# A change to a kernel

A Trainium2 kernel in Tile. Each change is traced through the code before it is run; then its result is given, and at the end why.

## The inputs

From the reference program:

~~~python
kernel_name = 'mk_adj_resnorm_d2_adj_512_7a4ee6'
def setup_inputs(seed: int = 0):
    np.random.seed(seed)
    _w = jnp.asarray
    def _rec_inputs():
        import jax
        import jax.numpy as jnp
        _gk = jax.random.key(seed)
        x = -0.0002928 + 1 * jax.random.normal(jax.random.fold_in(_gk, 1), (128, 128, 512), jnp.float32)
        _a = jax.random.bernoulli(jax.random.fold_in(_gk, 2), 0.125, (128, 128))
        _af = _a.astype(jnp.float32)
        adj = _af
        return x, adj
    x, adj = _rec_inputs()
    def _L0_gnn_setup():
        import jax, jax.numpy as jnp
        import numpy as np
        B, N, D, H = (4, 2048, 512, 8)
        HD = D // H
        key = jax.random.key(seed)
        ks = jax.random.split(key, 10)
        x = jax.random.normal(ks[0], (B, N, D), dtype=jnp.float32)
        adj = (jax.random.uniform(ks[1], (N, N)) < 0.1).astype(jnp.float32)
        s = 1.0 / np.sqrt(D)
        Wq = jax.random.normal(ks[2], (D, D), dtype=jnp.float32) * s
        Wk = jax.random.normal(ks[3], (D, D), dtype=jnp.float32) * s
        Wv = jax.random.normal(ks[4], (D, D), dtype=jnp.float32) * s
        Wo = jax.random.normal(ks[5], (D, D), dtype=jnp.float32) * s
        bq = jnp.zeros((D,), jnp.float32)
        bk = jnp.zeros((D,), jnp.float32)
        bv = jnp.zeros((D,), jnp.float32)
        bo = jnp.zeros((D,), jnp.float32)
        return {'x': x, 'adj': adj, 'Wq': Wq, 'bq': bq, 'Wk': Wk, 'bk': bk, 'Wv': Wv, 'bv': bv, 'Wo': Wo, 'bo': bo}
    _L0_gnn_all = _L0_gnn_setup()
    _L0_gnn_in = {k: v for k, v in _L0_gnn_all.items() if k in ('Wq', 'bq', 'Wk', 'bk', 'Wv', 'bv', 'Wo', 'bo', )}
    del _L0_gnn_all
    def _L1_gnn_setup():
        import jax, jax.numpy as jnp
        import numpy as np
        ALPHA = 0.2
        key = jax.random.key(seed)
        k0, k1, k2, k3 = jax.random.split(key, 4)
        B, N, C, F = (64, 1024, 512, 512)
        x = jax.random.normal(k0, (B, N, C), dtype=jnp.float32)
        W = jax.random.normal(k1, (C, F), dtype=jnp.float32) * (1.414 / np.sqrt(C + F))
        a = jax.random.normal(k2, (2 * F, 1), dtype=jnp.float32) * (1.414 / np.sqrt(2 * F + 1))
        beta = jnp.ones((1,), dtype=jnp.float32)
        mask = (jax.random.uniform(k3, (N, N)) < 0.3).astype(jnp.float32)
        return {'x': x, 'W': W, 'a': a, 'beta': beta, 'mask': mask}
    _L1_gnn_all = _L1_gnn_setup()
    _L1_gnn_in = {k: v for k, v in _L1_gnn_all.items() if k in ('W', 'a', 'beta', )}
    del _L1_gnn_all
    return {
        "x": x,
        "adj": adj,
        "L0_gnn_Wq": _L0_gnn_in["Wq"],
        "L0_gnn_bq": _L0_gnn_in["bq"],
        "L0_gnn_Wk": _L0_gnn_in["Wk"],
        "L0_gnn_bk": _L0_gnn_in["bk"],
        "L0_gnn_Wv": _L0_gnn_in["Wv"],
        "L0_gnn_bv": _L0_gnn_in["bv"],
        "L0_gnn_Wo": _L0_gnn_in["Wo"],
        "L0_gnn_bo": _L0_gnn_in["bo"],
        "L1_gnn_W": _L1_gnn_in["W"],
        "L1_gnn_a": _L1_gnn_in["a"],
        "L1_gnn_beta": _L1_gnn_in["beta"],
    }
~~~

## The kernel

This version passes the check below.

~~~python
from contextlib import ExitStack
import concourse.bass as bass
import concourse.tile as tile
from concourse import mybir
from concourse.masks import make_identity
from concourse._compat import with_exitstack
F32 = mybir.dt.float32
AF = mybir.ActivationFunctionType
ALU = mybir.AluOpType
AX = mybir.AxisListType
P = 128
Q = 32
EPS = 1e-5
ALPHA = 0.2
NEG = 1000000000.0
STEP = 41.0
@with_exitstack
def gnn_two_layers(
    ctx: ExitStack,
    tc: tile.TileContext,
    x: bass.AP,
    adj: bass.AP,
    wq: bass.AP,
    bq: bass.AP,
    wk: bass.AP,
    bk: bass.AP,
    wv: bass.AP,
    bv: bass.AP,
    wo: bass.AP,
    bo: bass.AP,
    w1: bass.AP,
    a1: bass.AP,
    beta: bass.AP,
    out: bass.AP,
):
    nc = tc.nc
    B, N, D = x.shape
    H = 8
    HD = D // H
    NC = D // P
    HP = H // 2
    G = 2
    NG = B // G
    HF = D // 2
    SCALE = 1.0 / HD**0.5
    assert N == P and NC == 2 * G and HP == NC
    cpool = ctx.enter_context(tc.tile_pool(name="const", bufs=1))
    grp = ctx.enter_context(tc.tile_pool(name="grp", bufs=2))
    wk2 = ctx.enter_context(tc.tile_pool(name="wk2", bufs=2))
    st = ctx.enter_context(tc.tile_pool(name="st", bufs=3))
    ps_mm = ctx.enter_context(tc.tile_pool(name="ps_mm", bufs=4, space=bass.MemoryType.PSUM))
    ps_sc = ctx.enter_context(tc.tile_pool(name="ps_sc", bufs=2, space=bass.MemoryType.PSUM))
    scr = ctx.enter_context(tc.tile_pool(name="scr", bufs=4, space=bass.MemoryType.DRAM))
    def load_blocks(g):
        t = grp.tile([P, G, 4, P], F32, tag="xb", name=f"xblk_{g}", bufs=2)
        for a in range(4):
            nc.sync.dma_start(
                out=t[a * Q : (a + 1) * Q].rearrange("r t b d -> r (t b) d"),
                in_=x[g * G : (g + 1) * G, :, a * P : (a + 1) * P].rearrange(
                    "t (b r) d -> r (t b) d", r=Q
                ),
            )
        return t
    def load_x(b):
        t = wk2.tile([P, D], F32, tag="x", name=f"x_{b}", bufs=4)
        nc.sync.dma_start(out=t, in_=x[b])
        return t
    def turned(name):
        return cpool.tile([P, NC, D], F32, tag=name, name=name)
    def load_turned(t, src, cols):
        for a in range(4):
            nc.sync.dma_start(
                out=t[a * Q : (a + 1) * Q, :, cols],
                in_=src[a * P : (a + 1) * P, cols].rearrange("(m c) f -> c m f", c=Q),
            )
    def broadcast(pool, src, n, name):
        t = pool.tile([P, n], F32, tag=name, name=name)
        nc.scalar.dma_start(out=t, in_=src.rearrange("(o n) -> o n", o=1).broadcast_to([P, n]))
        return t
    def column(src, name):
        t = cpool.tile([P, NC], F32, tag=name, name=name)
        nc.scalar.dma_start(out=t, in_=src.rearrange("(c p) -> p c", p=P))
        return t
    wv_sb, wq_sb, wk_sb = turned("wv_sb"), turned("wq_sb"), turned("wk_sb")
    xblk = {0: load_blocks(0)}
    for half in range(2):
        cols = slice(half * HF, (half + 1) * HF)
        load_turned(wq_sb, wq, cols)
        load_turned(wk_sb, wk, cols)
        if half == 0:
            bq_c = column(bq, "bq_c")
            bk_c = column(bk, "bk_c")
    load_turned(wv_sb, wv, slice(0, D))
    adj_sb = cpool.tile([P, N], F32, tag="adj_sb", name="adj_sb")
    nc.scalar.dma_start(out=adj_sb, in_=adj)
    xblk[1] = load_blocks(1)
    xn = {b: load_x(b) for b in range(G)}
    bo_b = broadcast(cpool, bo, D, "bo_b")
    bv_c = column(bv, "bv_c")
    beta_b = broadcast(cpool, beta, 1, "beta_b")
    a_b = broadcast(grp, a1.rearrange("f o -> (f o)"), 2 * D, "xb0")
    wo_sb = cpool.tile([P, NC, D], F32, tag="wo_sb", name="wo_sb")
    nc.sync.dma_start(out=wo_sb, in_=wo.rearrange("(c p) f -> p c f", p=P))
    w1_sb = cpool.tile([P, NC, D], F32, tag="w1_sb", name="w1_sb")
    nc.sync.dma_start(out=w1_sb, in_=w1.rearrange("(c p) f -> p c f", p=P))
    ident = cpool.tile([P, P], F32, tag="ident", name="ident")
    make_identity(nc, ident)
    mhalf = cpool.tile([P, G], F32, tag="mhalf", name="mhalf")
    nc.gpsimd.memset(mhalf, -0.5)
    amask = cpool.tile([P, N], F32, tag="amask", name="amask")
    nc.vector.tensor_scalar(amask, adj_sb, 1.0, NEG, ALU.subtract, ALU.mult)
    beta_i = cpool.tile([P, P], F32, tag="beta_i", name="beta_i")
    nc.vector.tensor_scalar(beta_i, ident, beta_b, None, ALU.mult)
    wa_row = [cpool.tile([P, D], F32, tag=f"wa_row{j}", name=f"wa_row{j}") for j in range(2)]
    wa_col = cpool.tile([P, 2, NC], F32, tag="wa_col", name="wa_col")
    def wa_columns():
        for j in range(2):
            for c in range(NC):
                t = wk2.tile([P, D], F32, tag="u", name=f"wa_t_{j}_{c}")
                nc.vector.scalar_tensor_tensor(
                    t, w1_sb[:, c, :], 1.0, a_b[:, j * D : (j + 1) * D], ALU.mult, ALU.mult,
                    accum_out=wa_col[:, j, c : c + 1],
                )
    def wa_rows():
        for j in range(2):
            pt = ps_mm.tile([P, NC, P], F32, tag="mm", name=f"pwa_{j}")
            for c in range(NC):
                nc.tensor.transpose(
                    pt[:, c, :], wa_col[:, j, c : c + 1].broadcast_to([P, P]), ident
                )
            mean = st.tile([P, 1], F32, tag="wm", name=f"wa_mean_{j}")
            row = wa_row[j]
            nc.vector.tensor_copy(row, pt.rearrange("p c n -> p (c n)"))
            nc.vector.reduce_sum(mean, row, axis=AX.X)
            nc.vector.tensor_scalar(mean, mean, 1.0 / D, None, ALU.mult)
            nc.vector.tensor_scalar(row, row, mean, None, ALU.subtract)
    xT, qT, kT, pqk, vb, pv = {}, {}, {}, {}, {}, {}
    def turn_x(g, t):
        if t == 0:
            xT[g] = grp.tile([P, NC, G * N], F32, tag="xT", name=f"xT_{g}")
        nc.vector.transpose(
            xT[g][:, :, t * N : (t + 1) * N].rearrange("p m (b r) -> p b m r", r=Q),
            xblk[g][:, t].rearrange("p b (m c) -> p b m c", c=Q),
        )
    def qk_chunk(g, m, w_sb, name):
        if m % 2 == 0:
            pqk[name, m // 2] = ps_mm.tile([P, 2, G * N], F32, tag="mm", name=f"p{name}_{g}_{m}")
        for c in range(NC):
            nc.tensor.matmul(
                pqk[name, m // 2][:, m % 2, :], w_sb[:, c, m * P : (m + 1) * P], xT[g][:, c, :],
                start=(c == 0), stop=(c == NC - 1),
            )
    def qk_evict(g, m, tiles, b_c, name):
        if m == 0:
            tiles[g] = grp.tile([P, NC, G * N], F32, tag=name, name=f"{name}_{g}")
        bias = b_c[:, m : m + 2].rearrange("p (m o) -> p m o", o=1)
        nc.vector.tensor_tensor(
            tiles[g][:, m : m + 2, :], pqk[name, m // 2], bias.broadcast_to([P, 2, G * N]), ALU.add
        )
    def v_product(b):
        g, i = divmod(b, G)
        pv[b] = ps_mm.tile([P, D], F32, tag="mm", name=f"pv_{b}")
        for c in range(NC):
            nc.tensor.matmul(
                pv[b], xT[g][:, c, i * N : (i + 1) * N], wv_sb[:, c, :],
                start=(c == 0), stop=(c == NC - 1),
            )
    def v_evict(b):
        vb[b] = wk2.tile([P, D], F32, tag="v", name=f"v_{b}", bufs=4)
        nc.scalar.copy(vb[b], pv.pop(b))
    psc, s_t, nmax, rsum, rinv, sb, scr_t, ab, xr = {}, {}, {}, {}, {}, {}, {}, {}, {}
    def scores(b):
        g, i = divmod(b, G)
        psc[b] = ps_sc.tile([P, 2, HP, N], F32, tag="sc", name=f"psc_{b}")
        rows = slice(i * N, (i + 1) * N)
        for m in range(HP):
            for j in range(2):
                feats = slice(j * HD, (j + 1) * HD)
                nc.tensor.matmul(
                    psc[b][:, j, m, :], qT[g][feats, m, rows], kT[g][feats, m, rows],
                    start=True, stop=True,
                )
    def mask(b):
        s_t[b] = wk2.tile([P, H, N], F32, tag="s", name=f"s_{b}")
        nc.vector.scalar_tensor_tensor(
            s_t[b], psc.pop(b).rearrange("p j m n -> p (j m) n"), SCALE,
            amask.rearrange("p (o n) -> p o n", o=1).broadcast_to([P, H, N]),
            ALU.mult, ALU.add,
        )
    def row_max(b):
        nmax[b] = st.tile([P, H], F32, tag="nmax", name=f"nmax_{b}")
        nc.vector.tensor_reduce(nmax[b], s_t[b], AX.X, ALU.max, negate=True)
    def exps(b):
        rsum[b] = st.tile([P, H], F32, tag="rsum", name=f"rsum_{b}")
        for h in range(H):
            nc.scalar.activation(
                s_t[b][:, h, :], s_t[b][:, h, :], AF.Exp, bias=nmax[b][:, h : h + 1],
                accum_out=rsum[b][:, h : h + 1],
            )
    def row_inv(b):
        rinv[b] = st.tile([P, H], F32, tag="rinv", name=f"rinv_{b}")
        nc.vector.reciprocal(rinv[b], rsum.pop(b))
    def normalise(b):
        sb[b] = wk2.tile([P, 4, H, Q], F32, tag="sb", name=f"sb_{b}")
        s = s_t.pop(b)
        for h in range(H):
            nc.scalar.mul(
                sb[b][:, :, h, :], s[:, h, :].rearrange("p (b c) -> p b c", c=Q),
                rinv[b][:, h : h + 1],
            )
    def attn_write(b):
        scr_t[b] = scr.tile([P, 4, H * Q], F32, tag="scr", name=f"scr_{b}")
        nc.sync.dma_start(out=scr_t[b], in_=sb.pop(b).rearrange("p b h c -> p b (h c)"))
    def attn_read(b):
        ab[b] = wk2.tile([P, 4, H * Q], F32, tag="ab", name=f"ab_{b}")
        for n in range(4):
            nc.sync.dma_start(
                out=ab[b][n * Q : (n + 1) * Q],
                in_=scr_t[b][:, n, :].rearrange("(a r) e -> r a e", r=Q),
            )
    def residual(b):
        xr[b] = wk2.tile([P, D], F32, tag="xr", name=f"xr_{b}", bufs=4)
        nc.gpsimd.tensor_tensor(xr[b], xn.pop(b), bo_b, ALU.add)
    attnT, po, oT, pw, y, x1, stats, mv, ve, rstd, s12 = ({} for _ in range(11))
    def turn_attn(b, half):
        if half == 0:
            attnT[b] = wk2.tile([P, H, N], F32, tag="attnT", name=f"attnT_{b}")
        rows = slice(2 * half, 2 * half + 2)
        nc.vector.transpose(
            attnT[b].rearrange("p h (a r) -> p a h r", r=Q)[:, rows],
            ab[b].rearrange("p a (h c) -> p a h c", c=Q)[:, rows],
        )
    def attend(b):
        po[b] = ps_mm.tile([P, NC, N], F32, tag="mm", name=f"po_{b}")
        for m in range(HP):
            for j in range(2):
                h = 2 * m + j
                nc.tensor.matmul(
                    po[b][j * HD : (j + 1) * HD, m, :],
                    vb[b][:, h * HD : (h + 1) * HD],
                    attnT[b][:, j * HP + m, :],
                    start=True, stop=True,
                )
    def attend_evict(b):
        oT[b] = wk2.tile([P, NC, N], F32, tag="oT", name=f"oT_{b}")
        nc.vector.tensor_tensor(
            oT[b], po.pop(b),
            bv_c.rearrange("p (m o) -> p m o", o=1).broadcast_to([P, NC, N]), ALU.add,
        )
    def project(b):
        pw[b] = ps_mm.tile([P, D], F32, tag="mm", name=f"pw_{b}")
        for c in range(NC):
            nc.tensor.matmul(
                pw[b], oT[b][:, c, :], wo_sb[:, c, :], start=(c == 0), stop=(c == NC - 1)
            )
    def residual_sum(b):
        y[b] = wk2.tile([P, D], F32, tag="y", name=f"y_{b}")
        nc.vector.tensor_tensor(y[b], pw.pop(b), xr.pop(b), ALU.add)
    def bn_stats(src, b, name):
        stats[b] = st.tile([P, nc.vector.BN_STATS_DIM], F32, tag="stats", name=f"stats_{name}_{b}")
        nc.vector.bn_stats(stats[b], src[b])
    def bn_aggr(b, name):
        g, i = divmod(b, G)
        if i == 0:
            mv[name, g] = st.tile(
                [P, G, nc.vector.BN_AGGR_DIM], F32, tag=f"mv{name}", name=f"mv_{name}_{g}"
            )
        nc.vector.bn_aggr(mv[name, g][:, i, :], stats.pop(b))
    def add_eps(g, name):
        ve[name, g] = st.tile([P, G], F32, tag=f"ve{name}", name=f"ve_{name}_{g}")
        nc.vector.tensor_scalar(ve[name, g], mv[name, g][:, :, 1], EPS, None, ALU.add)
    def inv_std(g, name):
        rstd[name, g] = st.tile([P, G], F32, tag=f"rstd{name}", name=f"rstd_{name}_{g}")
        nc.gpsimd.tensor_tensor(rstd[name, g], ve.pop((name, g)), mhalf, ALU.pow)
    def row_product(b, j):
        g, i = divmod(b, G)
        if i == 0 and j == 0:
            s12[g] = st.tile([P, G, 2], F32, tag="s12", name=f"s12_{g}")
        z = wk2.tile([P, D], F32, tag="u", name=f"ya_{b}_{j}")
        nc.vector.scalar_tensor_tensor(
            z, y[b], 1.0, wa_row[j], ALU.mult, ALU.mult, accum_out=s12[g][:, i, j : j + 1]
        )
    def scale_s(g):
        s = st.tile([P, G, 2], F32, tag="s12n", name=f"s12n_{g}")
        r = rstd["c", g].rearrange("p (i o) -> p i o", o=1).broadcast_to([P, G, 2])
        nc.vector.tensor_tensor(s, s12[g], r, ALU.mult)
        s12[g] = s
    def norm_c(b):
        g, i = divmod(b, G)
        x1[b] = wk2.tile([P, D], F32, tag="x1", name=f"x1_{b}", bufs=4)
        nc.vector.tensor_scalar(
            x1[b], y.pop(b), mv["c", g][:, i, 0:1], rstd["c", g][:, i : i + 1],
            ALU.subtract, ALU.mult,
        )
    pb, ev, ee, emax, esum, einv, att, pat, attT = ({} for _ in range(9))
    def spread_s2(g):
        pb[g] = ps_mm.tile([P, G, N], F32, tag="mm", name=f"pb_{g}")
        for i in range(G):
            nc.tensor.transpose(pb[g][:, i, :], s12[g][:, i, 1:2].broadcast_to([P, P]), ident)
    def edge(g, i):
        if i == 0:
            ev[g] = wk2.tile([P, G, N], F32, tag="ev", name=f"ev_{g}")
        nc.vector.scalar_tensor_tensor(
            ev[g][:, i, :], pb[g][:, i, :], s12[g][:, i, 0:1], adj_sb, ALU.add, ALU.mult
        )
    def leaky(g):
        ee[g] = wk2.tile([P, G, N], F32, tag="ee", name=f"ee_{g}")
        nc.vector.scalar_tensor_tensor(ee[g], ev[g], ALPHA, ev[g], ALU.mult, ALU.max)
    def edge_max(g):
        emax[g] = st.tile([P, G], F32, tag="emax", name=f"emax_{g}")
        nc.vector.tensor_reduce(emax[g], ee[g], AX.X, ALU.max, negate=True)
    def edge_exp(g):
        esum[g] = st.tile([P, G], F32, tag="esum", name=f"esum_{g}")
        for i in range(G):
            nc.scalar.activation(
                ee[g][:, i, :], ee[g][:, i, :], AF.Exp, bias=emax[g][:, i : i + 1],
                accum_out=esum[g][:, i : i + 1],
            )
    def edge_inv(g):
        einv[g] = st.tile([P, G], F32, tag="einv", name=f"einv_{g}")
        nc.vector.reciprocal(einv[g], esum.pop(g))
    def weights(g, i):
        if i == 0:
            att[g] = wk2.tile([P, G, N], F32, tag="att", name=f"att_{g}")
        nc.vector.scalar_tensor_tensor(
            att[g][:, i, :], ee[g][:, i, :], einv[g][:, i : i + 1], beta_i, ALU.mult, ALU.add
        )
    def turn_weights(g):
        pat[g] = ps_mm.tile([P, G, N], F32, tag="mm", name=f"pat_{g}")
        for i in range(G):
            nc.tensor.transpose(pat[g][:, i, :], att[g][:, i, :], ident)
    def weights_evict(g):
        attT[g] = wk2.tile([P, G, N], F32, tag="attT", name=f"attT_{g}")
        nc.vector.tensor_copy(attT[g], pat.pop(g))
    pz, zT, py, ex, u, nmr, o_t = ({} for _ in range(7))
    def aggregate(b):
        g, i = divmod(b, G)
        pz[b] = ps_mm.tile([P, NC, N], F32, tag="mm", name=f"pz_{b}")
        for c in range(NC):
            nc.tensor.matmul(
                pz[b][:, c, :], x1[b][:, c * P : (c + 1) * P], attT[g][:, i, :],
                start=True, stop=True,
            )
    def aggregate_evict(b):
        zT[b] = wk2.tile([P, NC, N], F32, tag="zT", name=f"zT_{b}")
        nc.scalar.copy(zT[b], pz.pop(b))
    def transform(b):
        py[b] = ps_mm.tile([P, D], F32, tag="mm", name=f"py_{b}")
        for c in range(NC):
            nc.tensor.matmul(
                py[b], zT[b][:, c, :], w1_sb[:, c, :], start=(c == 0), stop=(c == NC - 1)
            )
    def elu_exp(b):
        ex[b] = wk2.tile([P, D], F32, tag="ex", name=f"ex_{b}")
        nc.scalar.activation(ex[b], py[b], AF.Exp)
    def elu_max(b):
        u[b] = wk2.tile([P, D], F32, tag="uf", name=f"u_{b}", bufs=3)
        nc.vector.scalar_tensor_tensor(u[b], py.pop(b), 0.0, x1.pop(b), ALU.max, ALU.add)
    def elu_sum(b):
        nc.vector.scalar_tensor_tensor(u[b], ex.pop(b), 1.0, u[b], ALU.min, ALU.add)
    def shift(g):
        nmr[g] = st.tile([P, G], F32, tag="nmr", name=f"nmr_{g}")
        nc.vector.scalar_tensor_tensor(
            nmr[g], mv["f", g][:, :, 0], -1.0, rstd["f", g], ALU.mult, ALU.mult
        )
    def norm_f(b):
        g, i = divmod(b, G)
        o_t[b] = wk2.tile([P, D], F32, tag="o", name=f"o_{b}")
        nc.scalar.activation(
            o_t[b], u.pop(b), AF.Identity,
            bias=nmr[g][:, i : i + 1], scale=rstd["f", g][:, i : i + 1],
        )
    def store(b):
        nc.sync.dma_start(out=out[b], in_=o_t.pop(b))
    def fetch_blocks(g):
        if g not in xblk:
            xblk[g] = load_blocks(g)
    def fetch_x(b):
        if b not in xn:
            xn[b] = load_x(b)
    pieces = []
    def at(place, fn, *args):
        pieces.append((place, len(pieces), fn, args))
    def lay(g):
        t0 = g * STEP
        b0, b1 = g * G, g * G + 1
        def put(*rows):
            for place, fn, *args in rows:
                at(t0 + place, fn, *args)
        put(
            (-52.0, fetch_blocks, g), (-14.0, fetch_x, b0), (-13.0, fetch_x, b1),
            (19.7, attn_write, b0), (22.2, attn_write, b1),
            (22.7, attn_read, b0), (25.2, attn_read, b1),
            (87.5, store, b0), (88.0, store, b1),
            (-23.1, qk_chunk, g, 0, wq_sb, "qT"), (-21.4, qk_chunk, g, 1, wq_sb, "qT"),
            (-19.7, qk_chunk, g, 2, wq_sb, "qT"), (-17.7, qk_chunk, g, 3, wq_sb, "qT"),
            (-16.0, qk_chunk, g, 0, wk_sb, "kT"), (-14.2, qk_chunk, g, 1, wk_sb, "kT"),
            (-12.3, qk_chunk, g, 2, wk_sb, "kT"), (-8.7, qk_chunk, g, 3, wk_sb, "kT"),
            (2.0, scores, b0), (2.9, scores, b1), (4.0, v_product, b0), (7.5, v_product, b1),
            (41.0, attend, b0), (41.9, attend, b1), (52.0, project, b0), (55.4, project, b1),
            (64.2, spread_s2, g), (69.6, turn_weights, g),
            (71.5, aggregate, b0), (72.4, aggregate, b1),
            (75.2, transform, b0), (78.6, transform, b1),
            (-32.0, turn_x, g, 0), (-31.3, turn_x, g, 1),
            (-18.3, qk_evict, g, 0, qT, bq_c, "qT"), (-15.9, qk_evict, g, 2, qT, bq_c, "qT"),
            (-11.6, qk_evict, g, 0, kT, bk_c, "kT"), (-6.7, qk_evict, g, 2, kT, bk_c, "kT"),
            (4.2, mask, b0), (5.4, row_max, b0), (6.6, mask, b1), (7.9, row_max, b1),
            (11.3, row_inv, b0), (17.7, row_inv, b1),
            (30.1, turn_attn, b0, 0), (30.8, turn_attn, b0, 1),
            (31.5, turn_attn, b1, 0), (32.2, turn_attn, b1, 1),
            (43.6, attend_evict, b0), (44.3, attend_evict, b1),
            (55.7, residual_sum, b0), (56.4, bn_stats, y, b0, "c"), (57.1, row_product, b0, 0),
            (57.8, row_product, b0, 1), (58.5, bn_aggr, b0, "c"),
            (59.1, residual_sum, b1), (59.8, bn_stats, y, b1, "c"), (60.5, bn_aggr, b1, "c"),
            (60.7, add_eps, g, "c"), (60.9, row_product, b1, 0), (61.5, row_product, b1, 1),
            (62.2, scale_s, g), (62.4, norm_c, b0), (63.0, norm_c, b1),
            (64.5, edge, g, 0), (64.8, edge, g, 1), (65.2, leaky, g), (65.6, edge_max, g),
            (67.4, edge_inv, g), (67.5, weights, g, 0), (67.8, weights, g, 1),
            (69.9, weights_evict, g),
            (78.7, elu_max, b0), (79.4, elu_sum, b0), (80.1, bn_stats, u, b0, "f"),
            (80.8, bn_aggr, b0, "f"),
            (82.1, elu_max, b1), (82.8, elu_sum, b1), (83.5, bn_stats, u, b1, "f"),
            (84.2, bn_aggr, b1, "f"), (84.3, add_eps, g, "f"), (86.0, shift, g),
            (6.9, exps, b0), (11.4, v_evict, b0), (12.0, exps, b1), (16.7, v_evict, b1),
            (17.3, normalise, b0), (19.6, normalise, b1), (66.0, edge_exp, g),
            (72.5, aggregate_evict, b0), (73.4, aggregate_evict, b1),
            (78.6, elu_exp, b0), (82.0, elu_exp, b1), (86.2, norm_f, b0), (87.0, norm_f, b1),
            (3.6, residual, b0), (4.9, residual, b1),
            (60.8, inv_std, g, "c"), (84.5, inv_std, g, "f"),
        )
    for g in range(NG):
        lay(g)
    at(STEP - 6.0, wa_columns)
    at(STEP + 10.9, wa_rows)
    with tc.manual_schedule():
        for _, _, fn, args in sorted(pieces, key=lambda p: p[:2]):
            fn(*args)
_INS = [
    "x", "adj", "L0_gnn_Wq", "L0_gnn_bq", "L0_gnn_Wk", "L0_gnn_bk", "L0_gnn_Wv", "L0_gnn_bv",
    "L0_gnn_Wo", "L0_gnn_bo", "L1_gnn_W", "L1_gnn_a", "L1_gnn_beta",
]
_OUTS = [((128, 128, 512), "float32")]
def kernel(**inputs):
    import numpy as _np
    import concourse.bacc as _bacc
    import concourse.tile as _tile
    from concourse import mybir as _mybir
    from concourse.bass_utils import run_bass_kernel_spmd as _run
    nc = _bacc.Bacc("TRN2", target_bir_lowering=False, num_devices=1)
    arrays, args = {}, []
    for name in _INS:
        a = _np.ascontiguousarray(inputs[name])
        arrays[f"in_{name}_dram"] = a
        args.append(nc.dram_tensor(f"in_{name}_dram", a.shape, _mybir.dt.from_np(a.dtype), kind="ExternalInput").ap())
    for i, (shape, dtype) in enumerate(_OUTS):
        dt = _mybir.dt.from_np(_np.dtype(dtype))
        args.append(nc.dram_tensor(f"out_{i}_dram", shape, dt, kind="ExternalOutput").ap())
    with _tile.TileContext(nc) as tc:
        gnn_two_layers(tc, *args)
    r = _run(nc, [arrays], core_ids=[0])
    got = tuple(r.results[0][f"out_{i}_dram"] for i in range(len(_OUTS)))
    return got[0]
~~~

## The check

Each version is built for the chip and then run in the instruction-level simulator with its race detector on. The run must end, and the outputs must be finite and agree with the reference within bounds. A version can fail by a data race, a semaphore race, a deadlock, NaN or inf, wrong values, a read of memory that it has not written, or a refusal by the build. The simulator fills memory that was never written with NaN and refuses most reads of bytes that still belong to an earlier tile. Tile gives a tile its slot at its first write; tiles of one tag take their slots in the order in which the code first writes them, while other ready work may be reordered; a deadlock over slots is found when the kernel is built.

## Change 1, to the kernel above

~~~diff
--- before.py
+++ after.py
@@ -13,7 +13,7 @@
 EPS = 1e-5
 ALPHA = 0.2
 NEG = 1000000000.0
-STEP = 41.0
+STEP = 38.80
 @with_exitstack
 def gnn_two_layers(
     ctx: ExitStack,
@@ -48,11 +48,10 @@
     grp = ctx.enter_context(tc.tile_pool(name="grp", bufs=2))
     wk2 = ctx.enter_context(tc.tile_pool(name="wk2", bufs=2))
     st = ctx.enter_context(tc.tile_pool(name="st", bufs=3))
-    ps_mm = ctx.enter_context(tc.tile_pool(name="ps_mm", bufs=4, space=bass.MemoryType.PSUM))
-    ps_sc = ctx.enter_context(tc.tile_pool(name="ps_sc", bufs=2, space=bass.MemoryType.PSUM))
+    ps_mm = ctx.enter_context(tc.tile_pool(name="ps_mm", bufs=8, space=bass.MemoryType.PSUM))
     scr = ctx.enter_context(tc.tile_pool(name="scr", bufs=4, space=bass.MemoryType.DRAM))
     def load_blocks(g):
-        t = grp.tile([P, G, 4, P], F32, tag="xb", name=f"xblk_{g}", bufs=2)
+        t = grp.tile([P, G, 4, P], F32, tag="xb", name=f"xblk_{g}", bufs=1)
         for a in range(4):
             nc.sync.dma_start(
                 out=t[a * Q : (a + 1) * Q].rearrange("r t b d -> r (t b) d"),
@@ -62,7 +61,7 @@
             )
         return t
     def load_x(b):
-        t = wk2.tile([P, D], F32, tag="x", name=f"x_{b}", bufs=4)
+        t = wk2.tile([P, D], F32, tag="x", name=f"x_{b}", bufs=2)
         nc.sync.dma_start(out=t, in_=x[b])
         return t
     def turned(name):
@@ -93,12 +92,11 @@
     load_turned(wv_sb, wv, slice(0, D))
     adj_sb = cpool.tile([P, N], F32, tag="adj_sb", name="adj_sb")
     nc.scalar.dma_start(out=adj_sb, in_=adj)
-    xblk[1] = load_blocks(1)
     xn = {b: load_x(b) for b in range(G)}
     bo_b = broadcast(cpool, bo, D, "bo_b")
     bv_c = column(bv, "bv_c")
     beta_b = broadcast(cpool, beta, 1, "beta_b")
-    a_b = broadcast(grp, a1.rearrange("f o -> (f o)"), 2 * D, "xb0")
+    a_b = broadcast(cpool, a1.rearrange("f o -> (f o)"), 2 * D, "a_b")
     wo_sb = cpool.tile([P, NC, D], F32, tag="wo_sb", name="wo_sb")
     nc.sync.dma_start(out=wo_sb, in_=wo.rearrange("(c p) f -> p c f", p=P))
     w1_sb = cpool.tile([P, NC, D], F32, tag="w1_sb", name="w1_sb")
@@ -113,28 +111,40 @@
     nc.vector.tensor_scalar(beta_i, ident, beta_b, None, ALU.mult)
     wa_row = [cpool.tile([P, D], F32, tag=f"wa_row{j}", name=f"wa_row{j}") for j in range(2)]
     wa_col = cpool.tile([P, 2, NC], F32, tag="wa_col", name="wa_col")
-    def wa_columns():
-        for j in range(2):
-            for c in range(NC):
-                t = wk2.tile([P, D], F32, tag="u", name=f"wa_t_{j}_{c}")
-                nc.vector.scalar_tensor_tensor(
-                    t, w1_sb[:, c, :], 1.0, a_b[:, j * D : (j + 1) * D], ALU.mult, ALU.mult,
-                    accum_out=wa_col[:, j, c : c + 1],
-                )
-    def wa_rows():
-        for j in range(2):
-            pt = ps_mm.tile([P, NC, P], F32, tag="mm", name=f"pwa_{j}")
-            for c in range(NC):
-                nc.tensor.transpose(
-                    pt[:, c, :], wa_col[:, j, c : c + 1].broadcast_to([P, P]), ident
-                )
-            mean = st.tile([P, 1], F32, tag="wm", name=f"wa_mean_{j}")
-            row = wa_row[j]
-            nc.vector.tensor_copy(row, pt.rearrange("p c n -> p (c n)"))
-            nc.vector.reduce_sum(mean, row, axis=AX.X)
-            nc.vector.tensor_scalar(mean, mean, 1.0 / D, None, ALU.mult)
-            nc.vector.tensor_scalar(row, row, mean, None, ALU.subtract)
-    xT, qT, kT, pqk, vb, pv = {}, {}, {}, {}, {}, {}
+    def wa_column(j, c):
+        t = wk2.tile([P, D], F32, tag="u", name=f"wa_t_{j}_{c}", bufs=1)
+        nc.vector.scalar_tensor_tensor(
+            t, w1_sb[:, c, :], 1.0, a_b[:, j * D : (j + 1) * D], ALU.mult, ALU.mult,
+            accum_out=wa_col[:, j, c : c + 1],
+        )
+    wa_ps = {}
+    def wa_turn(j):
+        wa_ps[j] = ps_mm.tile([P, NC, P], F32, tag="mm", name=f"pwa_{j}")
+        for c in range(NC):
+            nc.tensor.transpose(
+                wa_ps[j][:, c, :], wa_col[:, j, c : c + 1].broadcast_to([P, P]), ident
+            )
+    def wa_centre(j):
+        mean = st.tile([P, 1], F32, tag="wm", name=f"wa_mean_{j}")
+        row = wa_row[j]
+        nc.vector.tensor_copy(row, wa_ps[j].rearrange("p c n -> p (c n)"))
+        nc.vector.reduce_sum(mean, row, axis=AX.X)
+        nc.vector.tensor_scalar(mean, mean, 1.0 / D, None, ALU.mult)
+        nc.vector.tensor_scalar(row, row, mean, None, ALU.subtract)
+    left = {}
+    def weight_sums(name, w_sb, eng):
+        t = cpool.tile([P, 3, G, HF], F32, tag=f"s_{name}", name=f"s_{name}")
+        a11, a21 = w_sb[:, :2, :HF], w_sb[:, :2, HF:]
+        a12, a22 = w_sb[:, 2:, :HF], w_sb[:, 2:, HF:]
+        s2, s3, s4 = t[:, 0], t[:, 1], t[:, 2]
+        eng.tensor_tensor(s3, a11, a21, ALU.subtract)
+        eng.tensor_tensor(a21, a21, a22, ALU.add)
+        eng.tensor_tensor(s2, a21, a11, ALU.subtract)
+        eng.tensor_tensor(s4, a12, s2, ALU.subtract)
+        left[name] = {1: a11, 2: a12, 3: s4, 4: a22, 5: a21, 6: s2, 7: s3}
+    xT, right, tx, qT, kT, vb, main, side, part = {}, {}, {}, {}, {}, {}, {}, {}, {}
+    BIAS = {"q": bq_c, "k": bk_c}
+    OUT = {"q": qT, "k": kT}
     def turn_x(g, t):
         if t == 0:
             xT[g] = grp.tile([P, NC, G * N], F32, tag="xT", name=f"xT_{g}")
@@ -142,57 +152,108 @@
             xT[g][:, :, t * N : (t + 1) * N].rearrange("p m (b r) -> p b m r", r=Q),
             xblk[g][:, t].rearrange("p b (m c) -> p b m c", c=Q),
         )
-    def qk_chunk(g, m, w_sb, name):
-        if m % 2 == 0:
-            pqk[name, m // 2] = ps_mm.tile([P, 2, G * N], F32, tag="mm", name=f"p{name}_{g}_{m}")
-        for c in range(NC):
-            nc.tensor.matmul(
-                pqk[name, m // 2][:, m % 2, :], w_sb[:, c, m * P : (m + 1) * P], xT[g][:, c, :],
-                start=(c == 0), stop=(c == NC - 1),
-            )
-    def qk_evict(g, m, tiles, b_c, name):
-        if m == 0:
-            tiles[g] = grp.tile([P, NC, G * N], F32, tag=name, name=f"{name}_{g}")
-        bias = b_c[:, m : m + 2].rearrange("p (m o) -> p m o", o=1)
-        nc.vector.tensor_tensor(
-            tiles[g][:, m : m + 2, :], pqk[name, m // 2], bias.broadcast_to([P, 2, G * N]), ALU.add
-        )
-    def v_product(b):
-        g, i = divmod(b, G)
-        pv[b] = ps_mm.tile([P, D], F32, tag="mm", name=f"pv_{b}")
-        for c in range(NC):
-            nc.tensor.matmul(
-                pv[b], xT[g][:, c, i * N : (i + 1) * N], wv_sb[:, c, :],
-                start=(c == 0), stop=(c == NC - 1),
-            )
-    def v_evict(b):
-        vb[b] = wk2.tile([P, D], F32, tag="v", name=f"v_{b}", bufs=4)
-        nc.scalar.copy(vb[b], pv.pop(b))
+    def x_sum(g, n):
+        b11, b12 = xT[g][:, :2, :N], xT[g][:, :2, N:]
+        b21, b22 = xT[g][:, 2:, :N], xT[g][:, 2:, N:]
+        if n == 1:
+            tx[g] = grp.tile([P, 4, 2, N], F32, tag="tx", name=f"tx_{g}")
+        t1, t2, t3, t4 = (tx[g][:, i] for i in range(4))
+        to, a, b = {1: (t1, b12, b11), 2: (t2, b22, t1), 3: (t3, b22, b12), 4: (t4, b21, t2)}[n]
+        nc.gpsimd.tensor_tensor(to, a, b, ALU.subtract)
+        right[g] = {1: b11, 2: b21, 3: b22, 4: t4, 5: t1, 6: t2, 7: t3}
+    def region(name, g, n):
+        if n in (7, 4):
+            return side[name, g]
+        return main[name, g][:, 1 if n == 2 else 0]
+    def product(name, g, n):
+        first = False
+        if n == 1:
+            main[name, g] = ps_mm.tile([P, 2, HF], F32, tag="mm", name=f"p{name}_{g}")
+            first = True
+        if n == 7:
+            if name == "k":
+                side["k", g] = side["qk", g][:, 1]
+            else:
+                t = ps_mm.tile([P, 2, HF], F32, tag="mm", name=f"e{name}_{g}")
+                side["qk", g] = t
+                side[name, g] = t[:, 0]
+                first = True
+        out = region(name, g, n)
+        a, b = left[name][n], right[g][n]
+        if name == "v":
+            for c in range(2):
+                nc.tensor.matmul(
+                    out, b[:, c, :], a[:, c, :], start=first and c == 0, stop=(c == 1), skip_group_check=True,
+                )
+        else:
+            for m in range(2):
+                for c in range(2):
+                    nc.tensor.matmul(
+                        out[:, m * N : (m + 1) * N], a[:, c, m * P : (m + 1) * P], b[:, c, :],
+                        start=first and m == 0 and c == 0, stop=(c == 1),
+                        skip_group_check=True,
+                    )
+    def take(name, g, n, dst, half):
+        src = region(name, g, n)
+        if name == "v":
+            nc.scalar.copy(dst, src)
+        else:
+            for m in range(2):
+                col = BIAS[name][:, 2 * half + m : 2 * half + m + 1]
+                nc.scalar.activation(
+                    dst[:, m, :], src[:, m * N : (m + 1) * N], AF.Identity, bias=col
+                )
+    def take_part(name, g, n, half):
+        shape = [P, HF] if name == "v" else [P, 2, N]
+        t = wk2.tile(shape, F32, tag=f"part{name}{n}", name=f"part_{name}{n}_{g}", bufs=1)
+        take(name, g, n, t, half)
+        part[name, g, n] = t
+    def block(name, g, i, j):
+        if name == "v":
+            return vb[g * G + j][:, i * HF : (i + 1) * HF]
+        return OUT[name][g][:, 2 * i : 2 * i + 2, j * N : (j + 1) * N]
+    def result(name, g):
+        if name == "v":
+            for b in range(g * G, (g + 1) * G):
+                vb[b] = wk2.tile([P, D], F32, tag="v", name=f"v_{b}")
+        else:
+            OUT[name][g] = grp.tile([P, NC, G * N], F32, tag=name, name=f"{name}T_{g}", bufs=1)
+    def take_block(name, g, i, j):
+        take(name, g, 3, block(name, g, i, j), i)
+    def add_block(name, g, i, j, n, m):
+        src = region(name, g, n)
+        if name != "v":
+            src = src.rearrange("p (m n) -> p m n", m=2)
+        nc.vector.tensor_tensor(block(name, g, i, j), src, part.pop((name, g, m)), ALU.add)
     psc, s_t, nmax, rsum, rinv, sb, scr_t, ab, xr = {}, {}, {}, {}, {}, {}, {}, {}, {}
     def scores(b):
         g, i = divmod(b, G)
-        psc[b] = ps_sc.tile([P, 2, HP, N], F32, tag="sc", name=f"psc_{b}")
+        psc[b] = [
+            ps_mm.tile([P, HP, N], F32, tag="mm", name=f"psc_{b}_{j}") for j in range(2)
+        ]
         rows = slice(i * N, (i + 1) * N)
         for m in range(HP):
             for j in range(2):
                 feats = slice(j * HD, (j + 1) * HD)
                 nc.tensor.matmul(
-                    psc[b][:, j, m, :], qT[g][feats, m, rows], kT[g][feats, m, rows],
+                    psc[b][j][:, m, :], qT[g][feats, m, rows], kT[g][feats, m, rows],
                     start=True, stop=True,
                 )
-    def mask(b):
-        s_t[b] = wk2.tile([P, H, N], F32, tag="s", name=f"s_{b}")
+    def mask(b, j):
+        if j == 0:
+            s_t[b] = wk2.tile([P, H, N], F32, tag="s", name=f"s_{b}")
         nc.vector.scalar_tensor_tensor(
-            s_t[b], psc.pop(b).rearrange("p j m n -> p (j m) n"), SCALE,
-            amask.rearrange("p (o n) -> p o n", o=1).broadcast_to([P, H, N]),
+            s_t[b][:, j * HP : (j + 1) * HP, :], psc[b][j], SCALE,
+            amask.rearrange("p (o n) -> p o n", o=1).broadcast_to([P, HP, N]),
             ALU.mult, ALU.add,
         )
     def row_max(b):
         nmax[b] = st.tile([P, H], F32, tag="nmax", name=f"nmax_{b}")
         nc.vector.tensor_reduce(nmax[b], s_t[b], AX.X, ALU.max, negate=True)
-    def exps(b):
-        rsum[b] = st.tile([P, H], F32, tag="rsum", name=f"rsum_{b}")
-        for h in range(H):
+    def exps(b, k):
+        if k == 0:
+            rsum[b] = st.tile([P, H], F32, tag="rsum", name=f"rsum_{b}")
+        for h in range(2 * k, 2 * k + 2):
             nc.scalar.activation(
                 s_t[b][:, h, :], s_t[b][:, h, :], AF.Exp, bias=nmax[b][:, h : h + 1],
                 accum_out=rsum[b][:, h : h + 1],
@@ -200,12 +261,12 @@
     def row_inv(b):
         rinv[b] = st.tile([P, H], F32, tag="rinv", name=f"rinv_{b}")
         nc.vector.reciprocal(rinv[b], rsum.pop(b))
-    def normalise(b):
-        sb[b] = wk2.tile([P, 4, H, Q], F32, tag="sb", name=f"sb_{b}")
-        s = s_t.pop(b)
-        for h in range(H):
+    def normalise(b, k):
+        if k == 0:
+            sb[b] = wk2.tile([P, 4, H, Q], F32, tag="sb", name=f"sb_{b}")
+        for h in range(2 * k, 2 * k + 2):
             nc.scalar.mul(
-                sb[b][:, :, h, :], s[:, h, :].rearrange("p (b c) -> p b c", c=Q),
+                sb[b][:, :, h, :], s_t[b][:, h, :].rearrange("p (b c) -> p b c", c=Q),
                 rinv[b][:, h : h + 1],
             )
     def attn_write(b):
@@ -261,7 +322,7 @@
         nc.vector.bn_stats(stats[b], src[b])
     def bn_aggr(b, name):
         g, i = divmod(b, G)
-        if i == 0:
+        if (name, g) not in mv:
             mv[name, g] = st.tile(
                 [P, G, nc.vector.BN_AGGR_DIM], F32, tag=f"mv{name}", name=f"mv_{name}_{g}"
             )
@@ -274,9 +335,9 @@
         nc.gpsimd.tensor_tensor(rstd[name, g], ve.pop((name, g)), mhalf, ALU.pow)
     def row_product(b, j):
         g, i = divmod(b, G)
-        if i == 0 and j == 0:
+        if g not in s12:
             s12[g] = st.tile([P, G, 2], F32, tag="s12", name=f"s12_{g}")
-        z = wk2.tile([P, D], F32, tag="u", name=f"ya_{b}_{j}")
+        z = wk2.tile([P, D], F32, tag="u", name=f"ya_{b}_{j}", bufs=1)
         nc.vector.scalar_tensor_tensor(
             z, y[b], 1.0, wa_row[j], ALU.mult, ALU.mult, accum_out=s12[g][:, i, j : j + 1]
         )
@@ -287,7 +348,7 @@
         s12[g] = s
     def norm_c(b):
         g, i = divmod(b, G)
-        x1[b] = wk2.tile([P, D], F32, tag="x1", name=f"x1_{b}", bufs=4)
+        x1[b] = wk2.tile([P, D], F32, tag="x1", name=f"x1_{b}", bufs=3)
         nc.vector.tensor_scalar(
             x1[b], y.pop(b), mv["c", g][:, i, 0:1], rstd["c", g][:, i : i + 1],
             ALU.subtract, ALU.mult,
@@ -354,7 +415,7 @@
         ex[b] = wk2.tile([P, D], F32, tag="ex", name=f"ex_{b}")
         nc.scalar.activation(ex[b], py[b], AF.Exp)
     def elu_max(b):
-        u[b] = wk2.tile([P, D], F32, tag="uf", name=f"u_{b}", bufs=3)
+        u[b] = wk2.tile([P, D], F32, tag="uf", name=f"u_{b}", bufs=2)
         nc.vector.scalar_tensor_tensor(u[b], py.pop(b), 0.0, x1.pop(b), ALU.max, ALU.add)
     def elu_sum(b):
         nc.vector.scalar_tensor_tensor(u[b], ex.pop(b), 1.0, u[b], ALU.min, ALU.add)
@@ -388,50 +449,70 @@
             for place, fn, *args in rows:
                 at(t0 + place, fn, *args)
         put(
-            (-52.0, fetch_blocks, g), (-14.0, fetch_x, b0), (-13.0, fetch_x, b1),
-            (19.7, attn_write, b0), (22.2, attn_write, b1),
-            (22.7, attn_read, b0), (25.2, attn_read, b1),
-            (87.5, store, b0), (88.0, store, b1),
-            (-23.1, qk_chunk, g, 0, wq_sb, "qT"), (-21.4, qk_chunk, g, 1, wq_sb, "qT"),
-            (-19.7, qk_chunk, g, 2, wq_sb, "qT"), (-17.7, qk_chunk, g, 3, wq_sb, "qT"),
-            (-16.0, qk_chunk, g, 0, wk_sb, "kT"), (-14.2, qk_chunk, g, 1, wk_sb, "kT"),
-            (-12.3, qk_chunk, g, 2, wk_sb, "kT"), (-8.7, qk_chunk, g, 3, wk_sb, "kT"),
-            (2.0, scores, b0), (2.9, scores, b1), (4.0, v_product, b0), (7.5, v_product, b1),
-            (41.0, attend, b0), (41.9, attend, b1), (52.0, project, b0), (55.4, project, b1),
-            (64.2, spread_s2, g), (69.6, turn_weights, g),
-            (71.5, aggregate, b0), (72.4, aggregate, b1),
-            (75.2, transform, b0), (78.6, transform, b1),
-            (-32.0, turn_x, g, 0), (-31.3, turn_x, g, 1),
-            (-18.3, qk_evict, g, 0, qT, bq_c, "qT"), (-15.9, qk_evict, g, 2, qT, bq_c, "qT"),
-            (-11.6, qk_evict, g, 0, kT, bk_c, "kT"), (-6.7, qk_evict, g, 2, kT, bk_c, "kT"),
-            (4.2, mask, b0), (5.4, row_max, b0), (6.6, mask, b1), (7.9, row_max, b1),
-            (11.3, row_inv, b0), (17.7, row_inv, b1),
-            (30.1, turn_attn, b0, 0), (30.8, turn_attn, b0, 1),
-            (31.5, turn_attn, b1, 0), (32.2, turn_attn, b1, 1),
-            (43.6, attend_evict, b0), (44.3, attend_evict, b1),
-            (55.7, residual_sum, b0), (56.4, bn_stats, y, b0, "c"), (57.1, row_product, b0, 0),
-            (57.8, row_product, b0, 1), (58.5, bn_aggr, b0, "c"),
-            (59.1, residual_sum, b1), (59.8, bn_stats, y, b1, "c"), (60.5, bn_aggr, b1, "c"),
-            (60.7, add_eps, g, "c"), (60.9, row_product, b1, 0), (61.5, row_product, b1, 1),
-            (62.2, scale_s, g), (62.4, norm_c, b0), (63.0, norm_c, b1),
-            (64.5, edge, g, 0), (64.8, edge, g, 1), (65.2, leaky, g), (65.6, edge_max, g),
-            (67.4, edge_inv, g), (67.5, weights, g, 0), (67.8, weights, g, 1),
-            (69.9, weights_evict, g),
-            (78.7, elu_max, b0), (79.4, elu_sum, b0), (80.1, bn_stats, u, b0, "f"),
-            (80.8, bn_aggr, b0, "f"),
-            (82.1, elu_max, b1), (82.8, elu_sum, b1), (83.5, bn_stats, u, b1, "f"),
-            (84.2, bn_aggr, b1, "f"), (84.3, add_eps, g, "f"), (86.0, shift, g),
-            (6.9, exps, b0), (11.4, v_evict, b0), (12.0, exps, b1), (16.7, v_evict, b1),
-            (17.3, normalise, b0), (19.6, normalise, b1), (66.0, edge_exp, g),
-            (72.5, aggregate_evict, b0), (73.4, aggregate_evict, b1),
-            (78.6, elu_exp, b0), (82.0, elu_exp, b1), (86.2, norm_f, b0), (87.0, norm_f, b1),
-            (3.6, residual, b0), (4.9, residual, b1),
-            (60.8, inv_std, g, "c"), (84.5, inv_std, g, "f"),
+            (-49.70, fetch_blocks, g), (-30.30, turn_x, g, 0), (-25.19, turn_x, g, 1),
+            (-24.32, x_sum, g, 1), (-23.62, x_sum, g, 2), (-23.41, product, "q", g, 1),
+            (-23.09, fetch_x, b1), (-22.92, x_sum, g, 3), (-22.52, product, "k", g, 1),
+            (-22.30, take_part, "q", g, 1, 0), (-21.83, fetch_x, b0),
+            (-21.41, take_part, "k", g, 1, 0), (-19.90, product, "q", g, 6),
+            (-18.79, take_part, "q", g, 6, 1), (-18.76, product, "k", g, 6),
+            (-18.73, x_sum, g, 4), (-17.87, product, "q", g, 7),
+            (-17.65, take_part, "k", g, 6, 1), (-16.98, product, "k", g, 7),
+            (-16.09, product, "q", g, 5), (-15.20, product, "q", g, 2),
+            (-14.98, take_part, "q", g, 5, 1), (-14.31, product, "k", g, 5),
+            (-14.14, result, "q", g), (-14.14, add_block, "q", g, 1, 1, 7, 5),
+            (-13.72, add_block, "q", g, 0, 0, 2, 1), (-13.20, take_part, "k", g, 5, 1),
+            (-13.17, product, "k", g, 2), (-12.36, result, "k", g),
+            (-12.36, add_block, "k", g, 1, 1, 7, 5), (-12.28, product, "q", g, 3),
+            (-11.94, add_block, "k", g, 0, 0, 2, 1), (-11.17, take_block, "q", g, 0, 1),
+            (-9.55, product, "k", g, 3), (-8.66, product, "q", g, 4),
+            (-8.44, take_block, "k", g, 0, 1), (-7.77, product, "k", g, 4),
+            (-7.55, add_block, "q", g, 1, 0, 4, 6), (-6.66, add_block, "k", g, 1, 0, 4, 6),
+            (0.19, residual, b1), (1.45, residual, b0), (1.97, scores, b0), (3.09, scores, b1),
+            (3.31, mask, b0, 0), (3.99, product, "v", g, 1), (4.00, mask, b0, 1),
+            (4.69, row_max, b0), (5.05, product, "v", g, 2), (5.27, take_part, "v", g, 1, 0),
+            (5.91, mask, b1, 0), (6.13, exps, b0, 0), (6.60, mask, b1, 1), (6.92, exps, b0, 1),
+            (7.29, row_max, b1), (7.71, exps, b0, 2), (8.50, exps, b0, 3), (9.15, result, "v", g),
+            (9.16, add_block, "v", g, 0, 0, 2, 1), (9.29, exps, b1, 0),
+            (9.36, product, "v", g, 6), (10.22, product, "v", g, 7),
+            (10.45, take_part, "v", g, 6, 1), (10.83, exps, b1, 1), (11.62, exps, b1, 2),
+            (12.41, exps, b1, 3), (12.60, row_inv, b0), (13.20, normalise, b0, 0),
+            (13.42, row_inv, b1), (13.84, normalise, b1, 0), (14.44, normalise, b1, 1),
+            (14.53, product, "v", g, 5), (15.62, take_part, "v", g, 5, 1),
+            (16.50, add_block, "v", g, 1, 1, 7, 5), (17.18, product, "v", g, 3),
+            (18.02, normalise, b1, 2), (18.04, product, "v", g, 4), (18.62, normalise, b1, 3),
+            (19.22, normalise, b0, 1), (19.44, attn_write, b1), (20.63, take_block, "v", g, 0, 1),
+            (21.73, add_block, "v", g, 1, 0, 4, 6), (22.44, attn_read, b1),
+            (23.11, normalise, b0, 2), (24.45, normalise, b0, 3), (25.27, attn_write, b0),
+            (27.29, turn_attn, b1, 0), (27.94, turn_attn, b1, 1), (28.27, attn_read, b0),
+            (32.57, turn_attn, b0, 0), (33.22, turn_attn, b0, 1), (38.80, attend, b0),
+            (39.91, attend, b1), (40.12, attend_evict, b0), (40.99, attend_evict, b1),
+            (44.73, project, b0), (48.38, residual_sum, b0), (49.07, bn_stats, y, b0, "c"),
+            (49.76, bn_aggr, b0, "c"), (49.89, project, b1), (49.96, row_product, b0, 0),
+            (50.68, row_product, b0, 1), (53.55, residual_sum, b1), (54.24, bn_stats, y, b1, "c"),
+            (54.93, bn_aggr, b1, "c"), (55.13, add_eps, g, "c"), (55.52, inv_std, g, "c"),
+            (56.24, row_product, b1, 0), (56.96, row_product, b1, 1), (57.68, scale_s, g),
+            (57.84, norm_c, b0), (58.36, norm_c, b1), (58.60, spread_s2, g), (59.07, edge, g, 0),
+            (59.38, edge, g, 1), (59.69, leaky, g), (60.11, edge_max, g), (60.76, edge_exp, g),
+            (62.14, edge_inv, g), (62.31, weights, g, 0), (62.62, weights, g, 1),
+            (64.19, turn_weights, g), (64.66, weights_evict, g), (66.22, aggregate, b0),
+            (67.14, aggregate, b1), (67.36, aggregate_evict, b0), (68.28, aggregate_evict, b1),
+            (70.73, transform, b0), (74.17, transform, b1), (74.39, elu_exp, b0),
+            (74.39, elu_max, b0), (75.21, elu_sum, b0), (75.90, bn_stats, u, b0, "f"),
+            (76.59, bn_aggr, b0, "f"), (77.83, elu_exp, b1), (77.83, elu_max, b1),
+            (99.77, elu_sum, b1), (106.19, bn_stats, u, b1, "f"), (106.88, bn_aggr, b1, "f"),
+            (107.08, add_eps, g, "f"), (107.47, inv_std, g, "f"), (108.41, shift, g),
+            (108.79, norm_f, b0), (109.55, norm_f, b1), (109.69, store, b0), (110.45, store, b1),
         )
     for g in range(NG):
         lay(g)
-    at(STEP - 6.0, wa_columns)
-    at(STEP + 10.9, wa_rows)
+    at(-23.71, weight_sums, "q", wq_sb, nc.vector)
+    at(-23.61, weight_sums, "k", wk_sb, nc.vector)
+    at(-23.51, weight_sums, "v", wv_sb, nc.gpsimd)
+    for j in range(2):
+        for c in range(NC):
+            at(10.0 + 4 * j + c, wa_column, j, c)
+        at(20.0 + j, wa_turn, j)
+        at(23.0 + j, wa_centre, j)
     with tc.manual_schedule():
         for _, _, fn, args in sorted(pieces, key=lambda p: p[:2]):
             fn(*args)
~~~

### Trace

1. Hunks in order.
- STEP goes 41.0 → 38.80.
- Pool `ps_sc` goes; `ps_mm` has 8 bufs.
- `xb` bufs 2→1, `x` 4→2, and the early `load_blocks(1)` goes. `a_b` moves to `cpool`.
- `wa_columns`/`wa_rows` become `wa_column`, `wa_turn`, `wa_centre`; tag `u` has bufs 1.
- `weight_sums` adds three constant tiles and overwrites one quarter of each weight.
- `qk_chunk`, `qk_evict`, `v_product`, `v_evict` become `x_sum`, `product`, `take*`, `add_block`; new tags `tx`, `part*`; qT/kT have bufs 1, `v` has 2.
- `scores` uses two PSUM tiles per b; `mask`, `exps`, `normalise` are split.
- `mv` and `s12` allocate on first use; `x1` has 3, `uf` 2.
- The table of places is rewritten.

2. Is the seven-product algebra right? With A = Wᵀ, `a21 = w_sb[:, :2, HF:]` is feature half 2, contraction half 1, so A21; `a12` is A12. In order: s3 = A11−A21, then a21 becomes A21+A22 = S1, s2 = S1−A11, s4 = A12−s2. s3 reads a21 before the overwrite. On the right, t1 = B12−B11, t2 = B22−t1, t3 = B22−B12, t4 = B21−t2.
 Products 1, 6, 5, 3 all go to `main[...][:, 0]`, 2 to index 1, and 7, 4 to `side`. Thus part 1 is M1, part 6 is M1+M6, part 5 is M1+M6+M5, and index 0 ends at M1+M6+M5+M3 = C12. `add_block(…1,1,7,5)` gives M7+M1+M6+M5 = C22; (0,0,2,1) gives M2+M1 = C11; (1,0,4,6) gives M7+M4+M1+M6 = C21, t4's sign matching the plus. The identities hold.

3. Does each take fall between the right products? For q: product 1 at −23.41, take −22.30, product 6 −19.90, take −18.79, product 5 −16.09, take −14.98, product 3 −12.28, take_block −11.17. Side: product 7 −17.87, add −14.14, product 4 −8.66, add −7.55. For k: −22.52, −21.41, −18.76, −17.65, −14.31, −13.20, −9.55, −8.44; side −16.98, −12.36, −7.77, −6.66. For v: 3.99, 5.27, 9.36, 10.45, 14.53, 15.62, 17.18, 20.63; side 10.22, 16.50, 18.04, 21.73. All are ordered. Product 2 precedes its add in all three (−15.20/−13.72, −13.17/−11.94, 5.05/9.16). `result` ties with `add_block` at −14.14 and −12.36, and `len(pieces)` puts `result` first.

4. Do the written-bits give these sums? `main` is 2×256 fp32 = 2 KiB, one bank. Product 1 starts only at m=0, c=0. The Trainium skill's PSUM page says that `first_mm` clears the bits of the whole bank over the written quadrants and that later matmuls overwrite where the bit is clear and add where it is set. So m=0,c=1 adds; m=1,c=0 finds clear bits and overwrites; c=1 adds; product 6 adds everywhere; product 2 meets clear columns 256–511 and overwrites. For `side`, q's product 7 starts; k's product 7, without start, lands in clear columns 256–511. q comes first (−17.87 before −16.98), so no later start in that bank wipes a sum. For v, `side["qk", g]` is rebound at 10.22, but q and k hold their own views, last used at −6.66. Sound.

5. Bias: `take` uses column 2·half+m. Part 1 half 0 goes to C11; parts 5 and 6 half 1 go to C22 and C21; take_block has half = i = 0 for C12. Each block gets its own half exactly once. v has none; `attend_evict` still adds `bv_c`.

6. Shapes and engines. q: a[:, c, 128 cols] by b[:, c, :] [P,128] into 128 columns. v: b[:, c, :] by a[:, c, :] [P,256] into 256. The `take` reads PSUM on ScalarE and `add_block` takes one PSUM input on VectorE. `x_sum` and the GpSimd `weight_sums` touch SBUF only. All start at partition 0. Legal.

7. Who writes what before first read, for g=0? x_sum 1 and 2 at −24.32 and −23.62 follow turn_x at −25.19; weight_sums at −23.71, −23.61, −23.51 precede product q1 at −23.41. t3 (−22.92) precedes product 7; t4 (−18.73) precedes product 4 (−8.66). `xblk[1]` is fetched at −10.90 and turned at 8.50. `xn` for g=1 is fetched at 15.71 and 16.97, used at 38.99. wa_columns run 10–17, turns 20–21, centres 23–24, first row_product 49.96. Nothing unwritten is read. Both v tiles receive four half-blocks in all, each two.

8. Could eight PSUM slots deadlock? Lifetimes modulo 38.8: main v 3.99–20.63; side v 10.22–21.73; main q 15.39–27.63; main k 16.28–30.36; side qk 20.93–32.14; psc b0 1.97–4.00 and b1 3.09–6.60, two each; po 0–2.19; pw 5.93–9.58 and 11.09–14.75; pb 19.80–20.58; pat 25.39–25.86; pz 27.42–29.48; py 31.93–0.23 of the next period. At 3.09 there are four psc; at 3.99 main v makes five. At 20.3: main v, side v, main q, main k, pb make five, plus in the first trip up to two pwa (which has no pb then). Near 20.93: side v, main q, main k, side qk. Never above eight, with every release earlier in program order. Even if slots were taken strictly in turn, main v sees only pw, side v, pw, main q, main k, pb behind it before 20.63.

9. Narrowed SBUF tags. `xb`: −49.70 to −25.19, 24.5 long, one slot. `x`: last read 1.45, next load 15.71. qT/kT: next writes at 24.66 and 26.44, last scores 3.09. `v`: 9.16 to 39.91, next first write 47.96. `uf`: b0 until 108.79, b1 until 109.55; next elu_max at 113.19. `ex` b1 until 99.77, next at 113.19. `x1`: gone at 77.83, next 96.64. `xr`, four slots: until 53.55, two groups on at 77.79. `xT`: 47.5 long in 77.6; `tx`: 42.4. Each `part` tag: e.g. q6 −18.79 to −7.55. `u` at one slot is written only. `st` with 3: `mvf` 76.59–108.79, under one period. None waits on a later instruction.

10. Order in split pieces: exps b1 end 12.41, row_inv 13.42, normalise b1 13.84–18.62, attn_write 19.44. b0: 8.50, 12.60, 13.20–24.45, 25.27. elu_exp is listed before elu_max at ties, so `py.pop` comes after. Good.

11. Bank conflicts. `scores` alternates row halves j; each j has its own tile, so row tiles that are live together never share a bank. ScalarE, VectorE and TensorE meet inside `main`, and VectorE and TensorE inside `side`, where Tile serialises same-bank accesses of a tile.

12. Space. Constants: weights 40960, sums 18432, a_b and wa_row 8192, bo_b 2048, four 512s, about 72 KB in all. grp: 4096+8192+8192+8192 = 28672. wk2: 99328. Together about 199.9 KB plus some 2 KB of `st`, against about 212,800. It fits by about 11 KB.

13. Weighing: no fault met. The riskiest new access is the unstarted product into k's half of the shared side bank; `first = True` on q's product 7, earlier in queue order, closes it. `skip_group_check`'s inner handling is not printed. The forecast is a pass.

Verdict before the run: it passes the check (chance of passing: 88 in 100).

### Result

The version passed the check.

## Why change 1 passed

A near version deadlocked:

~~~text
DeadlockException: Deadlock detected!
Tile sb_1_342 (needed by I-343, InstActivation from kernel.py::267) is waiting for a slot of tag 'sb' of pool 'wk2' (bufs=1); all of that tag's slots are held by sb_0_336.
If the tiles on a line above must be live at the same time, raise bufs= for their tag or give some of them another tag.
  line 538, in kernel: with _tile.TileContext(nc) as tc:
~~~

From that version to this one:

~~~diff
--- before.py
+++ after.py
@@ -184,5 +184,5 @@
             for c in range(2):
                 nc.tensor.matmul(
-                    out, b[:, c, :], a[:, c, :], start=first and c == 0, stop=(c == 1)
+                    out, b[:, c, :], a[:, c, :], start=first and c == 0, stop=(c == 1), skip_group_check=True,
                 )
         else:
@@ -192,4 +192,5 @@
                         out[:, m * N : (m + 1) * N], a[:, c, m * P : (m + 1) * P], b[:, c, :],
                         start=first and m == 0 and c == 0, stop=(c == 1),
+                        skip_group_check=True,
                     )
     def take(name, g, n, dst, half):
@@ -263,5 +264,5 @@
     def normalise(b, k):
         if k == 0:
-            sb[b] = wk2.tile([P, 4, H, Q], F32, tag="sb", name=f"sb_{b}", bufs=1)
+            sb[b] = wk2.tile([P, 4, H, Q], F32, tag="sb", name=f"sb_{b}")
         for h in range(2 * k, 2 * k + 2):
             nc.scalar.mul(
~~~

The place that could most easily have broken is the `sb` tag. `normalise` is now split in four, and its pieces interleave two tiles. `(13.20, normalise, b0, 0)` first writes sb_0, and `(13.84, normalise, b1, 0)` first writes sb_1. sb_0 still needs its pieces at 19.22, 23.11 and 24.45, and its reader `attn_write` comes at 25.27. sb_1 is read at 19.44.

Both tiles are therefore live from 13.84 to 19.44. `sb[b] = wk2.tile([P, 4, H, Q], F32, tag="sb", name=f"sb_{b}")` takes the pool's `bufs=2`, one slot for each. The next group first writes `sb` at 52.00, after both reads are issued.

The near version wrote `bufs=1` there. Its message names the pair: sb_1_342 waits for a slot "held by sb_0_336". sb_0 is released only after writes and a read that the table places behind sb_1's first write, so under `tc.manual_schedule()` neither could go on.

The deciding rule comes from the message and the code: tiles of one tag that must be live together need as many slots. The build stopped there, so the near run shows nothing about `skip_group_check=True`; its effect alone is not run.

On a chip. No chip run of this version is shown, and a pass in the simulator leaves that open.

The trace in hindsight. The forecast was right. No step put the `sb` slots to the test: step 9 walks the narrowed tags and passes over `sb`. Step 10 gives the times that settle it ("13.20–24.45, 25.27" against 13.84–18.62 and 19.44) but only as read-after-write order, and step 12 merely counts its bytes.

Step 9 is false in one number: "`mvf` 76.59–108.79". The last reader of `mv["f", g]` is `shift` at 108.41; `norm_f` reads `nmr` and `rstd`. The span is 31.82, still below 38.80.

The pass settles in the simulator the shared side bank of step 4, and at the build the eight PSUM slots of step 8 and the space of step 12. Step 13 left the inside of `skip_group_check` open.

To carry over. When per-tile work is split and the pieces of two tiles interleave in a fixed order, list for each tag the first write and last read of every tile, unchanged tags included, and count the tiles live together against the slots.
